# A change to a kernel

A Trainium2 kernel in Tile. Each change is traced through the code before it is run; then its result is given, and at the end why.

## The kernel

This version passes the check below. Lines that stand in the diff are not repeated here, as marked.

~~~python
from contextlib import ExitStack
import concourse.bass as bass
import concourse.tile as tile
from concourse import mybir
from concourse.bass import ts
from concourse.masks import make_identity
from concourse._compat import with_exitstack
F32 = mybir.dt.float32
AF = mybir.ActivationFunctionType
ALU = mybir.AluOpType
AX = mybir.AxisListType
PSUM = bass.MemoryType.PSUM
DRAM = bass.MemoryType.DRAM
P = 128
T = 512
NB = T // P
# ... lines 17 to 22 stand in the diff
def kernel_body(
    ctx: ExitStack,
    tc: tile.TileContext,
    x: bass.AP,
    w_in_t: bass.AP,
    w_conv: bass.AP,
    b_conv: bass.AP,
    w_dt_t: bass.AP,
    b_dt: bass.AP,
    w_bc_t: bass.AP,
    a_log: bass.AP,
    w_out_t: bass.AP,
    router_t: bass.AP,
    score_bias: bass.AP,
    gate_up_t: bass.AP,
    down_t: bass.AP,
    sh_gate_t: bass.AP,
    sh_up_t: bass.AP,
    sh_down_t: bass.AP,
    out: bass.AP,
):
    nc = tc.nc
    L, D = x.shape
    KD = D // P
    DI = w_dt_t.shape[0]
    M = DI // P
    NS = a_log.shape[1]
    TAPS = w_conv.shape[1]
    H = TAPS - 1
# ... lines 52 to 71 stand in the diff
        nc.vector.tensor_scalar_add(rstd, mv[:, :, 1], EPS)
        nc.scalar.activation(rstd, rstd, AF.Sqrt)
        nc.vector.reciprocal(rstd, rstd)
        for b, row in enumerate(rows):
# ... lines 76 to 81 stand in the diff
        p2 = c1.enter_context(tc.tile_pool(name="p2", bufs=2))
# ... lines 83 to 89 stand in the diff
            nc.sync.dma_start(t, x[ts(c, T), :].rearrange("(b p) d -> p b d", p=P))
            x_in[c] = t
        load_x(0)
        w_in = wp.tile([P, KD, 2 * DI], F32, tag="w_in", name="w_in")
        nc.sync.dma_start(w_in, w_in_t.rearrange("(k p) o -> p k o", p=P))
        wcv = wp.tile([P, M, TAPS], F32, tag="wcv", name="wcv")
        nc.sync.dma_start(wcv, w_conv.rearrange("(m p) k -> p m k", p=P))
        bcv = wp.tile([P, M], F32, tag="bcv", name="bcv")
        bdt = wp.tile([P, M], F32, tag="bdt", name="bdt")
        with nc.allow_non_contiguous_dma(reason="two small vectors"):
            nc.sync.dma_start(bcv, b_conv.rearrange("(m p) -> p m", p=P))
            nc.sync.dma_start(bdt, b_dt.rearrange("(m p) -> p m", p=P))
        w_bc = wp.tile([P, M, 2 * NS], F32, tag="w_bc", name="w_bc")
        nc.sync.dma_start(w_bc, w_bc_t.rearrange("(k p) o -> p k o", p=P))
        w_dt = wp.tile([P, M, DI], F32, tag="w_dt", name="w_dt")
        nc.sync.dma_start(w_dt, w_dt_t.rearrange("(k p) o -> p k o", p=P))
        aneg = wp.tile([P, M, NS], F32, tag="aneg", name="aneg")
        nc.sync.dma_start(aneg, a_log.rearrange("(m p) n -> p m n", p=P))
        w_out = wp.tile([P, M, D], F32, tag="w_out", name="w_out")
# ... lines 109 to 114 stand in the diff
        nc.vector.memset(hlast, 0.0)
        u_of, z_of, dt_of, bc_of, y_of = {}, {}, {}, {}, {}
        def front(c):
            xT = p1.tile([P, KD, T], F32, tag="xT", name=f"xT_{c}")
            u = p2.tile([P, M, T], F32, tag="u", name=f"u_{c}")
# ... lines 120 to 132 stand in the diff
                        )
                    nc.scalar.copy(xT[:, k, :], pt)
# ... lines 135 to 169 stand in the diff
                        start=(k == 0), stop=(k == M - 1),
                    )
                bc = p2.tile([2 * NS, T], F32, tag="bc", name=f"bc_{c}", bufs=1)
                nc.scalar.copy(bc, pb[: 2 * NS, :])
                bcd = dram.tile([2 * NS, T], F32, tag="bcd", name=f"bcd_{c}")
                nc.sync.dma_start(bcd, bc)
# ... lines 176 to 182 stand in the diff
                            start=(k == 0), stop=(k == M - 1),
                        )
                    nc.scalar.activation(
                        dt[:, m, :], pd, AF.Relu, bias=bdt[:, m : m + 1]
                    )
                    nc.scalar.activation(
                        e[:, m, :], pd, AF.Abs, bias=bdt[:, m : m + 1]
                    )
# ... lines 191 to 433 stand in the diff
    import concourse.tile as _tile
    from concourse import mybir as _mybir
    from concourse.bass_utils import run_bass_kernel_spmd as _run
    a = {k: np.asarray(v) for k, v in inputs.items()}
    x = a["L0_attn_x"]
    w_bc = np.stack([a["L0_attn_W_B"], a["L0_attn_W_C"]], axis=1)
    w_bc = w_bc.reshape(-1, w_bc.shape[-1])
    ins = {
        "x": x.reshape(-1, x.shape[-1]),
        "w_in_t": a["L0_attn_W_in"].T,
        "w_conv": a["L0_attn_W_conv"][:, 0, :],
        "b_conv": a["L0_attn_b_conv"],
        "w_dt_t": a["L0_attn_W_dt"].T,
        "b_dt": a["L0_attn_b_dt"],
        "w_bc_t": w_bc.T,
        "a_log": a["L0_attn_A_log"],
        "w_out_t": a["L0_attn_W_out"].T,
        "router_t": a["L0_ffn_router_weight"].T,
        "score_bias": a["L0_ffn_e_score_bias"],
        "gate_up_t": a["L0_ffn_gate_up_proj"].transpose(0, 2, 1),
        "down_t": a["L0_ffn_down_proj"].transpose(0, 2, 1),
        "sh_gate_t": a["L0_ffn_shared_gate_w"].T,
        "sh_up_t": a["L0_ffn_shared_up_w"].T,
        "sh_down_t": a["L0_ffn_shared_down_w"].T,
    }
    nc = _bacc.Bacc("TRN2", target_bir_lowering=False, num_devices=1)
    arrays, args = {}, []
    for name, v in ins.items():
        v = np.ascontiguousarray(v)
        arrays[f"in_{name}_dram"] = v
        args.append(
            nc.dram_tensor(
                f"in_{name}_dram", v.shape, _mybir.dt.from_np(v.dtype), kind="ExternalInput"
            ).ap()
        )
    shape = ins["x"].shape
    args.append(
        nc.dram_tensor(
            "out_0_dram", shape, _mybir.dt.from_np(np.dtype("float32")), kind="ExternalOutput"
        ).ap()
    )
    with _tile.TileContext(nc) as tc:
        kernel_body(tc, *args)
    r = _run(nc, [arrays], core_ids=[0])
    return r.results[0]["out_0_dram"].reshape(x.shape)
~~~

## The check

Each version is built for the chip and then run in the instruction-level simulator with its race detector on. The run must end, and the outputs must be finite and agree with the reference within bounds. A version can fail by a data race, a semaphore race, a deadlock, NaN or inf, wrong values, a read of memory that it has not written, or a refusal by the build. The simulator fills memory that was never written with NaN and refuses most reads of bytes that still belong to an earlier tile. Tile gives a tile its slot at its first write; tiles of one tag take their slots in the order in which the code first writes them, while other ready work may be reordered; a deadlock over slots is found when the kernel is built.

## Change 1, to the kernel above

~~~diff
--- before.py
+++ after.py
@@ -17,6 +17,8 @@
 EPS = 1e-5
 NORM_MIN = 1e-12
 TOP_K = 6
+BIG = 1073741824.0
+I32 = mybir.dt.int32
 PAD = -1.2345678e33
 GONE = -3.0e38
 @with_exitstack
@@ -52,20 +54,33 @@
     NC = L // T
     E = router_t.shape[1]
     IS = sh_gate_t.shape[1]
-    NG = 2
-    EG = 4
+    NSH = IS // P
+    ID = D
+    WT = D + 1
+    RW = WT + E
+    LANES = 2
+    SLOTS = L * TOP_K // P + E - 1
+    SLOTS += SLOTS % 2
+    DUMMY = float(SLOTS * P)
+    QC = -(-SLOTS // P)
+    full = [max(0, ((c + 1) * T * TOP_K // P - (E - 1)) // 2 * 2) for c in range(NC)]
+    full[NC - 1] = SLOTS
     const = ctx.enter_context(tc.tile_pool(name="const", bufs=1))
-    keep = ctx.enter_context(tc.tile_pool(name="keep", bufs=1))
-    stat = ctx.enter_context(tc.tile_pool(name="stat", bufs=2))
+    stat = ctx.enter_context(tc.tile_pool(name="stat", bufs=1))
+    q1 = ctx.enter_context(tc.tile_pool(name="q1", bufs=1))
+    q2 = ctx.enter_context(tc.tile_pool(name="q2", bufs=2))
     dram = ctx.enter_context(tc.tile_pool(name="dram", bufs=2, space=DRAM))
+    dr1 = ctx.enter_context(tc.tile_pool(name="dr1", bufs=1, space=DRAM))
+    ps_m = ctx.enter_context(tc.tile_pool(name="ps_m", bufs=2, space=PSUM))
+    def bank(name):
+        return ps_m.tile([P, T], F32, tag="mm", name=name)
     ident = const.tile([P, P], F32, tag="ident", name="ident")
     make_identity(nc, ident)
-    x1 = keep.tile([P, L // P, D], F32, tag="x1", name="x1")
     def layernorm(rows, name):
         n = len(rows)
         mv = stat.tile([P, n, 2], F32, tag="mv", name=f"mv_{name}")
         for b, row in enumerate(rows):
-            st = stat.tile([P, 6], F32, tag="bn", name=f"bn_{name}_{b}")
+            st = stat.tile([P, 6], F32, tag="bn", name=f"bn_{name}_{b}", bufs=2)
             nc.vector.bn_stats(st, row)
             nc.vector.bn_aggr(mv[:, b, :], st)
         rstd = stat.tile([P, n], F32, tag="rstd", name=f"rstd_{name}")
@@ -76,6 +91,382 @@
             nc.vector.tensor_scalar(
                 row, row, mv[:, b, 0:1], rstd[:, b : b + 1], ALU.subtract, ALU.mult
             )
+    def load_expert_constants():
+        nc.sync.dma_start(rw, router_t.rearrange("(k p) e -> p k e", p=P))
+        nc.sync.dma_start(sbias, score_bias.partition_broadcast(P))
+        nc.sync.dma_start(sg_w, sh_gate_t.rearrange("(k p) i -> p k i", p=P))
+        nc.sync.dma_start(su_w, sh_up_t.rearrange("(k p) i -> p k i", p=P))
+        nc.sync.dma_start(sd_w, sh_down_t.rearrange("(k p) d -> p k d", p=P))
+        nc.gpsimd.tensor_scalar_mul(sd_w, sd_w, 0.5)
+    rw = const.tile([P, KD, E], F32, tag="rw", name="rw")
+    sbias = const.tile([P, E], F32, tag="sbias", name="sbias")
+    sg_w = const.tile([P, KD, IS], F32, tag="sg_w", name="sg_w")
+    su_w = const.tile([P, KD, IS], F32, tag="su_w", name="su_w")
+    sd_w = const.tile([P, NSH, D], F32, tag="sd_w", name="sd_w")
+    ones = const.tile([P, P], F32, tag="ones", name="ones")
+    nc.vector.memset(ones, 1.0)
+    upto = const.tile([P, P], F32, tag="upto", name="upto")
+    nc.gpsimd.affine_select(
+        upto, ones, pattern=[[1, P]], compare_op=ALU.is_ge, fill=0.0,
+        base=0, channel_multiplier=-1,
+    )
+    rows_i = const.tile([P, L // P + 1], I32, tag="rows_i", name="rows_i")
+    nc.gpsimd.iota(rows_i, pattern=[[P, L // P + 1]], base=0, channel_multiplier=1)
+    place_i = const.tile([P, QC], I32, tag="place_i", name="place_i")
+    nc.gpsimd.iota(place_i, pattern=[[P * P, QC]], base=0, channel_multiplier=P)
+    place = const.tile([P, QC], F32, tag="place", name="place")
+    nc.vector.tensor_copy(place, place_i)
+    expert_i = const.tile([P, E], I32, tag="expert_i", name="expert_i")
+    nc.gpsimd.iota(expert_i, pattern=[[1, E]], base=0, channel_multiplier=0)
+    expert_no = const.tile([P, E], F32, tag="expert_no", name="expert_no")
+    nc.vector.tensor_copy(expert_no, expert_i)
+    blank = const.tile([P, RW], F32, tag="blank", name="blank")
+    nc.vector.memset(blank, 0.0)
+    nc.vector.tensor_copy(blank[:, ID : ID + 1].bitcast(I32), rows_i[:, L // P : L // P + 1])
+    run = const.tile([P, E], F32, tag="run", name="run")
+    given = const.tile([P, E], F32, tag="given", name="given")
+    done = const.tile([P, E], F32, tag="done", name="done")
+    opened = const.tile([P, E], F32, tag="opened", name="opened")
+    total = const.tile([P, 2], F32, tag="total", name="total")
+    lst = const.tile([P, 2, QC], F32, tag="lst", name="lst")
+    for t in (run, given, done, opened, total, lst):
+        nc.vector.memset(t, 0.0)
+    xs = dr1.tile([(SLOTS + 1) * P, RW], F32, tag="xs", name="xs")
+    acc = [dr1.tile([L + P, D], F32, tag=f"acc{i}", name=f"acc_{i}") for i in range(LANES)]
+    def blanked():
+        def rows(lo, hi):
+            def step():
+                nc.sync.dma_start(
+                    xs[lo * P : hi * P, :].rearrange("(j p) f -> p j f", p=P),
+                    blank.unsqueeze(1).to_broadcast([P, hi - lo, RW]),
+                )
+            return step
+        def sums(i):
+            def step():
+                lo = 0 if i else L // P
+                nc.sync.dma_start(
+                    acc[i][lo * P :, :].rearrange("(j p) f -> p j f", p=P),
+                    blank[:, :D].unsqueeze(1).to_broadcast([P, L // P + 1 - lo, D]),
+                )
+            return step
+        cuts = list(range(0, SLOTS, 28)) + [SLOTS + 1]
+        return [
+            *(rows(a, b) for a, b in zip(cuts[:-1], cuts[1:])),
+            *(sums(i) for i in range(LANES)),
+        ]
+    row_of, puts, adds = {}, [], []
+    def prepare(c):
+        row = row_of[c]
+        x1T = q1.tile([P, KD, T], F32, tag="x1T", name=f"x1T_{c}")
+        prob = stat.tile([P, NB, E], F32, tag="prob", name=f"prob_{c}")
+        mask = stat.tile([P, NB, E], F32, tag="mask", name=f"mask_{c}")
+        def transposed():
+            for k in range(KD):
+                pt = bank(f"pt_{c}_{k}")
+                for b in range(NB):
+                    nc.tensor.transpose(pt[:, ts(b, P)], row[:, b, ts(k, P)], ident)
+                nc.scalar.copy(x1T[:, k, :], pt)
+            nc.vector.tensor_copy(
+                row[:, :, ID : ID + 1].bitcast(I32),
+                rows_i[:, c * NB : (c + 1) * NB].unsqueeze(2),
+            )
+        def routed():
+            pr = bank(f"pr_{c}")
+            lg = pr[:, : NB * E].rearrange("p (b e) -> p b e", e=E)
+            for b in range(NB):
+                for k in range(KD):
+                    nc.tensor.matmul(
+                        lg[:, b, :], x1T[:, k, ts(b, P)], rw[:, k, :],
+                        start=(k == 0), stop=(k == KD - 1),
+                    )
+            mx = stat.tile([P, NB], F32, tag="mx", name=f"mx_{c}")
+            nc.vector.tensor_reduce(mx, lg, AX.X, ALU.max)
+            nc.vector.tensor_sub(
+                prob, lg, mx.unsqueeze(2).to_broadcast([P, NB, E])
+            )
+            nc.scalar.activation(prob, prob, AF.Exp)
+            sm = stat.tile([P, NB], F32, tag="sm", name=f"sm_{c}")
+            nc.vector.tensor_reduce(sm, prob, AX.X, ALU.add)
+            nc.vector.reciprocal(sm, sm)
+            nc.vector.tensor_mul(
+                prob, prob, sm.unsqueeze(2).to_broadcast([P, NB, E])
+            )
+        def picked():
+            score = stat.tile([P, NB, E + 2], F32, tag="score", name=f"score_{c}")
+            left = stat.tile([P, NB, E + 2], F32, tag="left", name=f"left_{c}")
+            top = stat.tile([P, NB, 8], F32, tag="top", name=f"top_{c}")
+            nc.vector.memset(score[:, :, E:], PAD)
+            nc.vector.tensor_add(
+                score[:, :, :E], prob, sbias.unsqueeze(1).to_broadcast([P, NB, E])
+            )
+            for b in range(NB):
+                nc.vector.max(top[:, b, :], score[:, b, :E])
+            nc.vector.memset(top[:, :, TOP_K:], PAD)
+            for b in range(NB):
+                nc.vector.match_replace(
+                    left[:, b, :], top[:, b, :], score[:, b, :], GONE
+                )
+            nc.vector.tensor_tensor(
+                mask, left[:, :, :E], score[:, :, :E], ALU.not_equal
+            )
+            nc.vector.tensor_mul(prob, mask, prob)
+            sm = stat.tile([P, NB], F32, tag="psm", name=f"psm_{c}")
+            nc.vector.tensor_reduce(sm, prob, AX.X, ALU.add)
+            nc.vector.tensor_scalar(sm, sm, NORM_MIN, 2.0, ALU.max, ALU.mult)
+            nc.vector.reciprocal(sm, sm)
+            nc.vector.tensor_mul(
+                row[:, :, WT:RW], prob, sm.unsqueeze(2).to_broadcast([P, NB, E])
+            )
+        at = stat.tile([P, NB, 8], I32, tag="at", name=f"at_{c}")
+        def sm_tile(what, shape=None):
+            return stat.tile(shape or [P, E], F32, tag=what, name=f"{what}_{c}")
+        def ranked():
+            before = sm_tile("before", [P, NB, E])
+            nc.vector.tensor_copy(before[:, 0, :], run)
+            for b in range(1, NB):
+                nc.vector.tensor_add(before[:, b, :], before[:, b - 1, :], mask[:, b - 1, :])
+            nc.vector.tensor_add(run, before[:, NB - 1, :], mask[:, NB - 1, :])
+            pk = bank(f"pk_{c}")
+            flat = pk[:, : NB * E]
+            nc.tensor.matmul(
+                flat, upto, mask.rearrange("p b e -> p (b e)"), start=True, stop=False
+            )
+            nc.tensor.matmul(
+                flat, ones, before.rearrange("p b e -> p (b e)"), start=False, stop=True
+            )
+            pc = bank(f"pc_{c}")
+            nc.tensor.matmul(pc[:, :E], ones, run, start=True, stop=True)
+            up, down = sm_tile("up"), sm_tile("down")
+            half = (P - 1) / 2.0
+            nc.vector.tensor_scalar(up, pc[:, :E], half, BIG, ALU.add, ALU.add)
+            nc.vector.tensor_scalar_add(up, up, -BIG)
+            if c < NC - 1:
+                nc.vector.tensor_scalar(down, pc[:, :E], -half, BIG, ALU.add, ALU.add)
+                nc.vector.tensor_scalar_add(down, down, -BIG)
+            else:
+                nc.vector.tensor_copy(down, up)
+            new, end, start = sm_tile("new"), sm_tile("end"), sm_tile("start")
+            nc.vector.tensor_sub(new, up, given)
+            nc.vector.tensor_tensor_scan(
+                end, ones[:, :E], new, total[:, 0:1], ALU.mult, ALU.add
+            )
+            nc.vector.tensor_sub(start, end, new)
+            off, delta = sm_tile("off"), sm_tile("delta")
+            nc.vector.tensor_sub(off, start, given)
+            nc.vector.scalar_tensor_tensor(
+                delta, opened, float(P), start, ALU.add, ALU.subtract
+            )
+            key = sm_tile("key", [P, NB, E])
+            pk3 = flat.rearrange("p (b e) -> p b e", e=E)
+            def wide(t):
+                return t.unsqueeze(1).to_broadcast([P, NB, E])
+            nc.vector.tensor_tensor(key, pk3, wide(given), ALU.is_le)
+            nc.vector.tensor_mul(key, key, wide(delta))
+            nc.vector.tensor_add(key, key, wide(off))
+            nc.vector.tensor_add(key, key, pk3)
+            nc.vector.tensor_mul(key, key, mask)
+            best = sm_tile("best", [P, NB, 8])
+            for b in range(NB):
+                nc.vector.max(best[:, b, :], key[:, b, :])
+            nc.vector.tensor_scalar_add(at, best, -1.0)
+            part, fin = sm_tile("part"), sm_tile("fin")
+            nc.vector.tensor_sub(part, given, done)
+            nc.vector.tensor_sub(fin, down, done)
+            fend, fstart = sm_tile("fend"), sm_tile("fstart")
+            nc.vector.tensor_tensor_scan(
+                fend, ones[:, :E], fin, total[:, 1:2], ALU.mult, ALU.add
+            )
+            nc.vector.tensor_sub(fstart, fend, fin)
+            base, first = sm_tile("base_e"), sm_tile("first")
+            nc.vector.tensor_sub(base, start, part)
+            nc.vector.scalar_tensor_tensor(
+                base, base, -DUMMY, fstart, ALU.add, ALU.subtract
+            )
+            nc.vector.scalar_tensor_tensor(first, part, 0.0, delta, ALU.is_gt, ALU.mult)
+            hot, one, val = (sm_tile(w, [P, QC, E]) for w in ("hot", "one", "val"))
+            for q in range(QC):
+                at_q = place[:, q : q + 1]
+                nc.vector.tensor_scalar(one[:, q, :], fend, at_q, None, ALU.is_le)
+                nc.vector.scalar_tensor_tensor(
+                    hot[:, q, :], fstart, at_q, one[:, q, :], ALU.is_le, ALU.subtract
+                )
+                nc.vector.scalar_tensor_tensor(
+                    one[:, q, :], fstart, at_q, hot[:, q, :], ALU.is_equal, ALU.mult
+                )
+                nc.vector.scalar_tensor_tensor(
+                    val[:, q, :], base, at_q, hot[:, q, :], ALU.add, ALU.mult
+                )
+            def wide_q(t):
+                return t.unsqueeze(1).to_broadcast([P, QC, E])
+            nc.vector.tensor_mul(one, one, wide_q(first))
+            nc.vector.tensor_add(val, val, one)
+            nc.vector.tensor_mul(hot, hot, wide_q(expert_no))
+            got = sm_tile("got", [P, 2, QC])
+            nc.vector.tensor_reduce(got[:, 0, :], val, AX.X, ALU.add)
+            nc.vector.tensor_reduce(got[:, 1, :], hot, AX.X, ALU.add)
+            nc.vector.tensor_add(lst, lst, got)
+            li = stat.tile([P, 2, QC], I32, tag="li", name=f"li_{c}")
+            nc.vector.tensor_scalar_add(li[:, 0, :], lst[:, 0, :], DUMMY)
+            nc.vector.tensor_copy(li[:, 1, :], lst[:, 1, :])
+            order = dram.tile([2, QC * P], I32, tag="order", name=f"order_{c}")
+            with nc.allow_non_contiguous_dma(reason="two short lists"):
+                nc.sync.dma_start(order.rearrange("v (q p) -> p v q", p=P), li)
+            order_of[c] = order
+            moved = sm_tile("moved")
+            nc.vector.scalar_tensor_tensor(
+                moved, end, -float(P), opened, ALU.add, ALU.subtract
+            )
+            nc.vector.scalar_tensor_tensor(moved, new, 0.0, moved, ALU.is_gt, ALU.mult)
+            nc.vector.tensor_add(opened, opened, moved)
+            nc.vector.tensor_copy(given, up)
+            nc.vector.tensor_copy(done, down)
+            nc.vector.tensor_copy(total[:, 0:1], end[:, E - 1 : E])
+            nc.vector.tensor_copy(total[:, 1:2], fend[:, E - 1 : E])
+        def put(b):
+            def step():
+                for k in range(TOP_K):
+                    i = nc.gpsimd.indirect_dma_start(
+                        out=xs,
+                        out_offset=bass.IndirectOffsetOnAxis(ap=at[:, b, k : k + 1], axis=0),
+                        in_=row[:, b, :],
+                        in_offset=None,
+                    )
+                    for j in puts:
+                        tc.declare_no_dep(i.ins, j, reason="rows of their own")
+                    puts.append(i.ins)
+            return step
+        hms = []
+        def shared(i):
+            def step():
+                pg = bank(f"spg_{c}_{i}")
+                for k in range(KD):
+                    nc.tensor.matmul(
+                        pg, sg_w[:, k, ts(i, P)], x1T[:, k, :],
+                        start=(k == 0), stop=(k == KD - 1),
+                    )
+                gt = q1.tile([P, T], F32, tag="sg", name=f"sg_{c}_{i}")
+                nc.scalar.activation(gt, pg, AF.Tanh, scale=0.5)
+                hm = q2.tile([P, T], F32, tag="shm", name=f"shm_{c}_{i}")
+                nc.vector.scalar_tensor_tensor(hm, gt, 1.0, pg, ALU.add, ALU.mult)
+                pu = bank(f"spu_{c}_{i}")
+                for k in range(KD):
+                    nc.tensor.matmul(
+                        pu, su_w[:, k, ts(i, P)], x1T[:, k, :],
+                        start=(k == 0), stop=(k == KD - 1),
+                    )
+                nc.vector.tensor_mul(hm, hm, pu)
+                hms.append(hm)
+            return step
+        def based():
+            base = q1.tile([P, NB, D], F32, tag="base", name=f"base_{c}")
+            for h in range(NB // 2):
+                po = bank(f"spo_{c}_{h}").rearrange("p (b d) -> p b d", d=D)
+                for b in range(2):
+                    for i in range(NSH):
+                        nc.tensor.matmul(
+                            po[:, b, :], hms[i][:, ts(2 * h + b, P)], sd_w[:, i, :],
+                            start=(i == 0), stop=(i == NSH - 1),
+                        )
+                nc.vector.tensor_add(
+                    base[:, 2 * h : 2 * h + 2, :], po, row[:, 2 * h : 2 * h + 2, :D]
+                )
+            i = nc.sync.dma_start(
+                acc[0][ts(c, T), :].rearrange("(b p) d -> p b d", p=P), base
+            )
+            for j in adds:
+                tc.declare_no_dep(i.ins, j, reason="rows of earlier chunks")
+        return [
+            transposed, routed, picked, ranked, *(put(b) for b in range(NB)),
+            *(shared(i) for i in range(NSH)), based,
+        ]
+    order_of, values = {}, {}
+    def loaded(c, j):
+        if (j - full[c - 1] if c else j) % 4 == 0:
+            n = min(4, full[c] - j)
+            v = [
+                nc.values_load_multi_w_load_instructions(
+                    order_of[c][w : w + 1, j : j + n],
+                    engines=[mybir.EngineType.SP], min_val=0, max_val=most,
+                    skip_runtime_bounds_check_because="the lists hold rows and experts",
+                )[1]
+                for w, most in enumerate((SLOTS * P, E - 1))
+            ]
+            for i in range(n):
+                values[j + i] = v[0][i], v[1][i]
+        xt = q2.tile([P, 2, D + 1], F32, tag="xt", name=f"xt_{j}")
+        wt = q2.tile([P, 2], F32, tag="wt", name=f"wt_{j}")
+        gu, dn = [], []
+        for i in range(2):
+            r, e = values[j + i]
+            rows = xs[bass.ds(r, P), :]
+            nc.sync.dma_start(xt[:, i, :], rows[:, : D + 1])
+            with nc.allow_non_contiguous_dma(reason="one weight a row"):
+                nc.sync.dma_start(wt[:, i : i + 1], xs[bass.ds(r, P), bass.ds(e + WT, 1)])
+            t = q2.tile([P, KD, 2 * P], F32, tag="gu", name=f"gu_{j + i}", bufs=4)
+            nc.sync.dma_start(
+                t, gate_up_t[bass.ds(e, 1), :, :].rearrange("o (k p) i -> p (o k) i", p=P)
+            )
+            gu.append(t)
+            t = q2.tile([P, D], F32, tag="dn", name=f"dn_{j + i}", bufs=4)
+            nc.sync.dma_start(t, down_t[bass.ds(e, 1), :, :].rearrange("o p d -> p (o d)"))
+            dn.append(t)
+        return xt, wt, gu, dn
+    def turned(j, xt):
+        pt = bank(f"pt_{j}")
+        pt4 = pt.rearrange("p (i k t) -> p i k t", i=2, k=KD)
+        for i in range(2):
+            for k in range(KD):
+                nc.tensor.transpose(pt4[:, i, k, :], xt[:, i, ts(k, P)], ident)
+        xT = q2.tile([P, 2, KD, P], F32, tag="xsT", name=f"xsT_{j}")
+        nc.scalar.copy(xT.rearrange("p i k t -> p (i k t)"), pt)
+        return xT
+    def middle(j, xT, gu):
+        pg = bank(f"pg_{j}").rearrange("p (h i t) -> p h i t", h=2, i=2)
+        for h in range(2):
+            for i in range(2):
+                for k in range(KD):
+                    nc.tensor.matmul(
+                        pg[:, h, i, :], gu[i][:, k, ts(h, P)], xT[:, i, k, :],
+                        start=(k == 0), stop=(k == KD - 1),
+                    )
+        gt = q2.tile([P, 2, P], F32, tag="gt", name=f"gt_{j}")
+        nc.scalar.activation(gt, pg[:, 0, :, :], AF.Tanh, scale=0.5)
+        hm = q2.tile([P, 2, P], F32, tag="hm", name=f"hm_{j}")
+        nc.vector.scalar_tensor_tensor(gt, gt, 1.0, pg[:, 0, :, :], ALU.add, ALU.mult)
+        nc.vector.tensor_mul(hm, gt, pg[:, 1, :, :])
+        return hm
+    def outer(j, hm, dn, wt, xt):
+        po = bank(f"po_{j}").rearrange("p (i d) -> p i d", i=2)
+        yt = q2.tile([P, 2, D], F32, tag="yt", name=f"yt_{j}")
+        for i in range(2):
+            nc.tensor.matmul(po[:, i, :], hm[:, i, :], dn[i], start=True, stop=True)
+        for i in range(2):
+            nc.scalar.mul(yt[:, i, :], po[:, i, :], wt[:, i : i + 1])
+            a = nc.gpsimd.indirect_dma_start(
+                out=acc[i % LANES],
+                out_offset=bass.IndirectOffsetOnAxis(
+                    ap=xt[:, i, ID : ID + 1].bitcast(I32), axis=0
+                ),
+                in_=yt[:, i, :],
+                in_offset=None,
+                compute_op=ALU.add,
+            )
+            adds.append(a.ins)
+    def tiles(c):
+        js = list(range(full[c - 1] if c else 0, full[c], 2))
+        st = {}
+        def stage(i):
+            def step():
+                if i < len(js):
+                    st[i] = loaded(c, js[i])
+                if 0 <= i - 1 < len(js):
+                    j, k = js[i - 1], i - 1
+                    xt, wt, gu, dn = st.pop(k)
+                    xT = turned(j, xt)
+                    hm = middle(j, xT, gu)
+                    outer(j, hm, dn, wt, xt)
+            return step
+        return [stage(i) for i in range(len(js) + 1)] if js else []
     with ExitStack() as c1:
         wp = c1.enter_context(tc.tile_pool(name="w1", bufs=1))
         p1 = c1.enter_context(tc.tile_pool(name="p1", bufs=1))
@@ -83,7 +474,6 @@
         p3 = c1.enter_context(tc.tile_pool(name="p3", bufs=3))
         ps_y = c1.enter_context(tc.tile_pool(name="ps_y", bufs=1, space=PSUM))
         ps_a = c1.enter_context(tc.tile_pool(name="ps_a", bufs=2, space=PSUM))
-        ps_m = c1.enter_context(tc.tile_pool(name="ps_m", bufs=2, space=PSUM))
         x_in = {}
         def load_x(c):
             t = p3.tile([P, NB, D], F32, tag="x", name=f"x_{c}")
@@ -109,6 +499,10 @@
         nc.sync.dma_start(w_out, w_out_t.rearrange("(k p) o -> p k o", p=P))
         nc.scalar.activation(aneg, aneg, AF.Exp)
         nc.vector.tensor_scalar_mul(aneg, aneg, -1.0)
+        taps = wp.tile([P, M, TAPS, P], F32, tag="taps", name="taps")
+        for m in range(M):
+            for k in range(TAPS):
+                nc.gpsimd.tensor_scalar_mul(taps[:, m, k, :], ident, wcv[:, m, k : k + 1])
         xin = wp.tile([P, M, H + T], F32, tag="xin", name="xin")
         nc.vector.memset(xin[:, :, T : T + H], 0.0)
         hlast = wp.tile([P, NS, M], F32, tag="hlast", name="hlast")
@@ -120,13 +514,12 @@
             z = p2.tile([P, M, T], F32, tag="z", name=f"z_{c}")
             dt = p2.tile([P, M, T], F32, tag="dt", name=f"dt_{c}")
             e = p1.tile([P, M, T], F32, tag="e", name=f"e_{c}")
-            ln = p1.tile([P, M, T], F32, tag="ln", name=f"ln_{c}")
             u_of[c], z_of[c], dt_of[c] = u, z, dt
             if c + 1 < NC:
                 load_x(c + 1)
             def transposed():
                 for k in range(KD):
-                    pt = ps_m.tile([P, T], F32, tag="mm", name=f"pxt_{c}_{k}")
+                    pt = bank(f"pxt_{c}_{k}")
                     for b in range(NB):
                         nc.tensor.transpose(
                             pt[:, ts(b, P)], x_in[c][:, b, ts(k, P)], ident
@@ -135,35 +528,35 @@
                 nc.gpsimd.tensor_copy(xin[:, :, 0:H], xin[:, :, T : T + H])
             def projected(m):
                 def step():
-                    px = ps_m.tile([P, T], F32, tag="mm", name=f"px_{c}_{m}")
+                    px = bank(f"px_{c}_{m}")
                     for k in range(KD):
                         nc.tensor.matmul(
                             px, w_in[:, k, ts(m, P)], xT[:, k, :],
                             start=(k == 0), stop=(k == KD - 1),
                         )
                     nc.scalar.copy(xin[:, m, H:], px)
-                    nc.scalar.activation(
-                        u[:, m, :], px, AF.Identity,
-                        bias=bcv[:, m : m + 1], scale=wcv[:, m, H : H + 1],
-                    )
-                    pz = ps_m.tile([P, T], F32, tag="mm", name=f"pz_{c}_{m}")
+                    pz = bank(f"pz_{c}_{m}")
                     for k in range(KD):
                         nc.tensor.matmul(
                             pz, w_in[:, k, ts(M + m, P)], xT[:, k, :],
                             start=(k == 0), stop=(k == KD - 1),
                         )
                     nc.scalar.copy(z[:, m, :], pz)
-                    for k in range(H):
-                        nc.vector.scalar_tensor_tensor(
-                            u[:, m, :], xin[:, m, k : k + T], wcv[:, m, k : k + 1],
-                            u[:, m, :], ALU.mult, ALU.add,
-                        )
+                    pv = bank(f"pv_{c}_{m}")
+                    for k in range(TAPS):
+                        nc.tensor.matmul(
+                            pv, taps[:, m, k, :], xin[:, m, k : k + T],
+                            start=(k == 0), stop=(k == TAPS - 1),
+                        )
+                    nc.scalar.activation(
+                        u[:, m, :], pv, AF.Identity, bias=bcv[:, m : m + 1]
+                    )
                 return step
             def gated():
                 nc.scalar.activation(u, u, AF.Silu)
                 nc.scalar.activation(z, z, AF.Silu)
             def b_and_c():
-                pb = ps_m.tile([P, T], F32, tag="mm", name=f"pb_{c}")
+                pb = bank(f"pb_{c}")
                 for k in range(M):
                     nc.tensor.matmul(
                         pb[: 2 * NS, :], w_bc[:, k, :], u[:, k, :],
@@ -176,7 +569,7 @@
                 bc_of[c] = bcd
             def stepped(m):
                 def step():
-                    pd = ps_m.tile([P, T], F32, tag="mm", name=f"pd_{c}_{m}")
+                    pd = bank(f"pd_{c}_{m}")
                     for k in range(M):
                         nc.tensor.matmul(
                             pd, w_dt[:, k, ts(m, P)], u[:, k, :],
@@ -191,243 +584,127 @@
                 return step
             def exponent():
                 nc.scalar.activation(e, e, AF.Exp, scale=-1.0)
+            def lost(m):
+                def step():
+                    w = p1.tile([P, T], F32, tag="w", name=f"w_{c}_{m}")
+                    nc.vector.tensor_scalar(
+                        w, e[:, m, :], 1.0, 1.0, ALU.add, ALU.subtract
+                    )
+                    nc.vector.tensor_sub(w, e[:, m, :], w)
+                    nc.vector.tensor_add(dt[:, m, :], dt[:, m, :], w)
+                return step
             def logarithm():
-                nc.scalar.activation(ln, e, AF.Ln, bias=1.0)
+                nc.scalar.activation(e, e, AF.Ln, bias=1.0)
             def softplus(m):
                 def step():
-                    w = p2.tile([P, T], F32, tag="w", name=f"w_{c}_{m}")
-                    nc.vector.tensor_scalar(
-                        w, e[:, m, :], 1.0, 1.0, ALU.add, ALU.subtract
-                    )
-                    nc.vector.tensor_sub(w, e[:, m, :], w)
-                    nc.vector.tensor_add(w, w, ln[:, m, :])
-                    nc.vector.tensor_add(dt[:, m, :], dt[:, m, :], w)
+                    nc.vector.tensor_add(dt[:, m, :], dt[:, m, :], e[:, m, :])
                     nc.vector.tensor_mul(u[:, m, :], u[:, m, :], dt[:, m, :])
                 return step
             return [
                 transposed, *(projected(m) for m in range(M)), gated, b_and_c,
-                *(stepped(m) for m in range(M)), exponent, logarithm,
+                *(stepped(m) for m in range(M)), exponent,
+                *(lost(m) for m in range(M)), logarithm,
                 *(softplus(m) for m in range(M)),
             ]
         def tail(c):
             z, y = z_of[c], y_of[c]
-            def projected(b):
+            row = q1.tile([P, NB, RW], F32, tag="row", name=f"row_{c}")
+            row_of[c] = row
+            def projected(h):
                 def step():
-                    row = x1[:, c * NB + b, :]
-                    po = ps_m.tile([P, T], F32, tag="mm", name=f"po_{c}_{b}")
-                    for k in range(M):
-                        nc.tensor.matmul(
-                            po[:, :D], z[:, k, ts(b, P)], w_out[:, k, :],
-                            start=(k == 0), stop=(k == M - 1),
-                        )
-                    nc.vector.tensor_add(row, po[:, :D], x_in[c][:, b, :])
+                    po = bank(f"px1_{c}_{h}").rearrange("p (b d) -> p b d", d=D)
+                    for b in range(2):
+                        for k in range(M):
+                            nc.tensor.matmul(
+                                po[:, b, :], z[:, k, ts(2 * h + b, P)], w_out[:, k, :],
+                                start=(k == 0), stop=(k == M - 1),
+                            )
+                    nc.vector.tensor_add(
+                        row[:, 2 * h : 2 * h + 2, :D], po, x_in[c][:, 2 * h : 2 * h + 2, :]
+                    )
                 return step
             def normalized():
-                layernorm([x1[:, c * NB + b, :] for b in range(NB)], f"a{c}")
+                layernorm([row[:, b, :D] for b in range(NB)], f"a{c}")
             for m in range(M):
                 nc.vector.tensor_mul(z[:, m, :], y[m], z[:, m, :])
-            return [*(projected(b) for b in range(NB)), normalized]
-        def scan(c, steps):
+            return [*(projected(h) for h in range(NB // 2)), normalized]
+        def scan(c, work):
             u, dt, bcd = u_of[c], dt_of[c], bc_of[c]
             y = [
                 ps_y.tile([P, T], F32, tag=f"y{m}", name=f"y_{c}_{m}") for m in range(M)
             ]
             y_of[c] = y
-            done = 0
+            work = sorted(work, key=lambda w: w[0])
+            done_ = 0
             for n in range(NS):
-                if n % NG == 0:
-                    bcb = p3.tile([P, 2 * NG, T], F32, tag="bcb", name=f"bcb_{c}_{n}")
-                    nc.sync.dma_start(
-                        bcb, bcd[2 * n : 2 * (n + NG), :].partition_broadcast(P)
-                    )
-                bn = bcb[:, 2 * (n % NG), :]
-                cn = bcb[:, 2 * (n % NG) + 1, :]
-                du = p2.tile([P, M, T], F32, tag="du", name=f"du_{c}_{n}")
-                nc.gpsimd.tensor_mul(
-                    du, u, bn.unsqueeze(1).to_broadcast([P, M, T])
-                )
-                for m in range(M):
-                    h = ps_a.tile([P, T], F32, tag="h", name=f"h_{c}_{n}_{m}")
-                    nc.scalar.activation(
-                        h, dt[:, m, :], AF.Exp, scale=aneg[:, m, n : n + 1]
-                    )
-                    nc.vector.tensor_tensor_scan(
-                        h, h, du[:, m, :], hlast[:, n, m : m + 1], ALU.mult, ALU.add
-                    )
-                    if c + 1 < NC:
-                        nc.scalar.copy(hlast[:, n, m : m + 1], h[:, T - 1 : T])
-                    hc = p2.tile([P, T], F32, tag="hc", name=f"hc_{c}_{n}_{m}", bufs=4)
-                    nc.vector.tensor_mul(hc, h, cn)
-                    nc.tensor.matmul(
-                        y[m], ident, hc, start=(n == 0), stop=(n == NS - 1)
-                    )
-                upto = len(steps) * (n + 1) // NS
-                for step in steps[done:upto]:
-                    step()
-                done = upto
+                bcb = p3.tile([P, 2, T], F32, tag="bcb", name=f"bcb_{c}_{n}")
+                nc.sync.dma_start(bcb, bcd[2 * n : 2 * n + 2, :].partition_broadcast(P))
+                bn, cn = bcb[:, 0, :], bcb[:, 1, :]
+                for g in range(M // 2):
+                    du = p2.tile([P, 2, T], F32, tag="du", name=f"du_{c}_{n}_{g}")
+                    nc.gpsimd.tensor_mul(
+                        du, u[:, 2 * g : 2 * g + 2, :],
+                        bn.unsqueeze(1).to_broadcast([P, 2, T]),
+                    )
+                    for i in range(2):
+                        m = 2 * g + i
+                        h = ps_a.tile([P, T], F32, tag="h", name=f"h_{c}_{n}_{m}")
+                        nc.scalar.activation(
+                            h, dt[:, m, :], AF.Exp, scale=aneg[:, m, n : n + 1]
+                        )
+                        nc.vector.tensor_tensor_scan(
+                            h, h, du[:, i, :], hlast[:, n, m : m + 1], ALU.mult, ALU.add
+                        )
+                        if c + 1 < NC:
+                            nc.scalar.copy(hlast[:, n, m : m + 1], h[:, T - 1 : T])
+                        hc = p3.tile([P, T], F32, tag="hc", name=f"hc_{c}_{n}_{m}")
+                        nc.vector.tensor_mul(hc, h, cn)
+                        nc.tensor.matmul(
+                            y[m], ident, hc, start=(n == 0), stop=(n == NS - 1)
+                        )
+                    now = (2 * n + g + 1) / (2.0 * NS)
+                    while done_ < len(work) and work[done_][0] < now:
+                        work[done_][1]()
+                        done_ += 1
+            for _, step in work[done_:]:
+                step()
+        def spread(steps, lo, hi):
+            return [(lo + (hi - lo) * i / len(steps), s) for i, s in enumerate(steps)]
         for step in front(0):
             step()
-        behind = []
+        load_expert_constants()
         for c in range(NC):
-            ahead = front(c + 1) if c + 1 < NC else []
-            scan(c, behind + ahead)
-            behind = tail(c)
-        for step in behind:
+            work = []
+            if c == 0:
+                work += spread(blanked(), 0.0, 0.9)
+            else:
+                work += spread(tail(c - 1), 0.0, 0.08)
+                work += spread(prepare(c - 1), 0.08, 0.4)
+                if full[c - 1]:
+                    work += spread(tiles(c - 1), 0.4, 1.0)
+            if c + 1 < NC:
+                work += spread(front(c + 1), 0.15, 0.95)
+            scan(c, work)
+        for step in tail(NC - 1):
             step()
-    wp = ctx.enter_context(tc.tile_pool(name="w2", bufs=1))
-    p2 = ctx.enter_context(tc.tile_pool(name="q2", bufs=2))
-    p3 = ctx.enter_context(tc.tile_pool(name="q3", bufs=3))
-    ps_o = ctx.enter_context(tc.tile_pool(name="ps_o", bufs=1, space=PSUM))
-    ps_g = ctx.enter_context(tc.tile_pool(name="ps_g", bufs=4, space=PSUM))
-    rw = wp.tile([P, KD, E], F32, tag="rw", name="rw")
-    nc.sync.dma_start(rw, router_t.rearrange("(k p) e -> p k e", p=P))
-    sbias = wp.tile([P, E], F32, tag="sbias", name="sbias")
-    nc.sync.dma_start(sbias, score_bias.partition_broadcast(P))
-    sg_w = wp.tile([P, KD, IS], F32, tag="sg_w", name="sg_w")
-    nc.sync.dma_start(sg_w, sh_gate_t.rearrange("(k p) i -> p k i", p=P))
-    su_w = wp.tile([P, KD, IS], F32, tag="su_w", name="su_w")
-    nc.sync.dma_start(su_w, sh_up_t.rearrange("(k p) i -> p k i", p=P))
-    sd_w = wp.tile([P, IS // P, D], F32, tag="sd_w", name="sd_w")
-    nc.sync.dma_start(sd_w, sh_down_t.rearrange("(k p) d -> p k d", p=P))
-    gu_w, dn_w = [], []
-    x1T_of, cmb_of = {}, {}
-    def prepare(c):
-        x1T = p2.tile([P, KD, T], F32, tag="x1T", name=f"x1T_{c}")
-        x1T_of[c] = x1T
-        prob = stat.tile([P, NB, E], F32, tag="prob", name=f"prob_{c}")
-        pick = stat.tile([P, NB, E], F32, tag="pick", name=f"pick_{c}")
-        def transposed():
-            for k in range(KD):
-                pt = ps_g.tile([P, T], F32, tag="g", name=f"pt_{c}_{k}")
-                for b in range(NB):
-                    nc.tensor.transpose(
-                        pt[:, ts(b, P)], x1[:, c * NB + b, ts(k, P)], ident
-                    )
-                nc.vector.tensor_copy(x1T[:, k, :], pt)
-        def routed():
-            pr = ps_g.tile([P, T], F32, tag="g", name=f"pr_{c}")
-            lg = pr[:, : NB * E].rearrange("p (b e) -> p b e", e=E)
-            for b in range(NB):
-                for k in range(KD):
-                    nc.tensor.matmul(
-                        lg[:, b, :], x1T[:, k, ts(b, P)], rw[:, k, :],
-                        start=(k == 0), stop=(k == KD - 1),
-                    )
-            mx = stat.tile([P, NB], F32, tag="mx", name=f"mx_{c}")
-            nc.vector.tensor_reduce(mx, lg, AX.X, ALU.max)
-            nc.vector.tensor_sub(
-                prob, lg, mx.unsqueeze(2).to_broadcast([P, NB, E])
-            )
-            nc.scalar.activation(prob, prob, AF.Exp)
-            sm = stat.tile([P, NB], F32, tag="sm", name=f"sm_{c}")
-            nc.vector.tensor_reduce(sm, prob, AX.X, ALU.add)
-            nc.vector.reciprocal(sm, sm)
-            nc.vector.tensor_mul(
-                prob, prob, sm.unsqueeze(2).to_broadcast([P, NB, E])
-            )
-        def picked():
-            score = stat.tile([P, NB, E + 2], F32, tag="score", name=f"score_{c}")
-            left = stat.tile([P, NB, E + 2], F32, tag="left", name=f"left_{c}")
-            top = stat.tile([P, NB, 8], F32, tag="top", name=f"top_{c}")
-            nc.gpsimd.memset(score[:, :, E:], PAD)
-            nc.vector.tensor_add(
-                score[:, :, :E], prob, sbias.unsqueeze(1).to_broadcast([P, NB, E])
-            )
-            for b in range(NB):
-                nc.vector.max(top[:, b, :], score[:, b, :E])
-            nc.vector.memset(top[:, :, TOP_K:], PAD)
-            for b in range(NB):
-                nc.vector.match_replace(
-                    left[:, b, :], top[:, b, :], score[:, b, :], GONE
-                )
-            nc.vector.tensor_tensor(
-                pick, left[:, :, :E], score[:, :, :E], ALU.not_equal
-            )
-            nc.vector.tensor_mul(pick, pick, prob)
-            sm = stat.tile([P, NB], F32, tag="sm", name=f"psm_{c}")
-            nc.vector.tensor_reduce(sm, pick, AX.X, ALU.add)
-            nc.vector.tensor_scalar_max(sm, sm, NORM_MIN)
-            nc.vector.reciprocal(sm, sm)
-            nc.vector.tensor_mul(
-                pick, pick, sm.unsqueeze(2).to_broadcast([P, NB, E])
-            )
-        def spread():
-            pc = ps_g.tile([P, T], F32, tag="g", name=f"pc_{c}")
-            for b in range(NB):
-                nc.tensor.transpose(pc[:E, ts(b, P)], pick[:, b, :], ident)
-            ct = p2.tile([E, T], F32, tag="ct", name=f"ct_{c}", bufs=1)
-            nc.vector.tensor_copy(ct, pc[:E, :])
-            cd = dram.tile([E, T], F32, tag="cd", name=f"cd_{c}")
-            nc.sync.dma_start(cd, ct)
-            cmb_of[c] = cd
-        return [transposed, routed, picked, spread]
-    steps = prepare(0)
-    for step in steps:
+        for step in prepare(NC - 1):
+            step()
+        rest = tiles(NC - 1)
+        for step in rest[:2]:
+            step()
+    for step in rest[2:]:
         step()
-    for e in range(E):
-        t = wp.tile([P, KD, 2 * P], F32, tag=f"gu{e}", name=f"gu_{e}")
-        nc.sync.dma_start(t, gate_up_t[e].rearrange("(k p) i -> p k i", p=P))
-        gu_w.append(t)
-        t = wp.tile([P, D], F32, tag=f"dn{e}", name=f"dn_{e}")
-        nc.sync.dma_start(t, down_t[e])
-        dn_w.append(t)
-    NSH = IS // P
-    acc_of, wide = {}, {}
-    def first(c, i):
-        x1T = x1T_of[c]
-        pg = ps_g.tile([P, T], F32, tag="g", name=f"pg_{c}_{i}")
-        pu = ps_g.tile([P, T], F32, tag="g", name=f"pu_{c}_{i}")
-        e = i - NSH
-        for k in range(KD):
-            w = sg_w[:, k, ts(i, P)] if e < 0 else gu_w[e][:, k, :P]
-            nc.tensor.matmul(pg, w, x1T[:, k, :], start=(k == 0), stop=(k == KD - 1))
-        for k in range(KD):
-            w = su_w[:, k, ts(i, P)] if e < 0 else gu_w[e][:, k, P:]
-            nc.tensor.matmul(pu, w, x1T[:, k, :], start=(k == 0), stop=(k == KD - 1))
-        g = p3.tile([P, T], F32, tag="g", name=f"g_{c}_{i}")
-        nc.scalar.activation(g, pg, AF.Silu)
-        hm = p3.tile([P, T], F32, tag="hm", name=f"hm_{c}_{i}")
-        if e >= 0:
-            if e % EG == 0:
-                cb = p3.tile([P, EG, T], F32, tag="cb", name=f"cb_{c}_{e}", bufs=2)
-                nc.sync.dma_start(cb, cmb_of[c][e : e + EG, :].partition_broadcast(P))
-                wide[0] = cb
-            nc.gpsimd.tensor_mul(g, g, wide[0][:, e % EG, :])
-        nc.vector.tensor_mul(hm, g, pu)
-        return hm
-    def second(c, i, hm):
-        w = sd_w[:, i, :] if i < NSH else dn_w[i - NSH]
-        if i == 0:
-            acc_of[c] = [
-                ps_o.tile([P, D], F32, tag=f"o{b}", name=f"o_{c}_{b}") for b in range(NB)
-            ]
-        for b in range(NB):
-            nc.tensor.matmul(
-                acc_of[c][b], hm[:, ts(b, P)], w,
-                start=(i == 0), stop=(i == NSH + E - 1),
-            )
-    def finish(c):
-        o = p2.tile([P, NB, D], F32, tag="out", name=f"out_{c}")
-        for b in range(NB):
-            nc.vector.tensor_add(o[:, b, :], acc_of[c][b], x1[:, c * NB + b, :])
-        layernorm([o[:, b, :] for b in range(NB)], f"f{c}")
-        nc.sync.dma_start(out[ts(c, T), :].rearrange("(b p) d -> p b d", p=P), o)
-    held = None
+    f2 = ctx.enter_context(tc.tile_pool(name="f2", bufs=3))
     for c in range(NC):
-        ahead = prepare(c + 1) if c + 1 < NC else []
-        for i in range(NSH + E):
-            hm = first(c, i)
-            if held is not None:
-                second(*held)
-                if held[1] == NSH + E - 1:
-                    finish(held[0])
-            held = (c, i, hm)
-            if i >= 8 and i % 4 == 0 and ahead:
-                ahead.pop(0)()
-        for step in ahead:
-            step()
-    second(*held)
-    finish(held[0])
+        o = []
+        for i in range(LANES):
+            t = f2.tile([P, NB, D], F32, tag=f"out{i}", name=f"out_{c}_{i}")
+            nc.sync.dma_start(t, acc[i][ts(c, T), :].rearrange("(b p) d -> p b d", p=P))
+            o.append(t)
+        for t in o[1:]:
+            nc.gpsimd.tensor_add(o[0], o[0], t)
+        layernorm([o[0][:, b, :] for b in range(NB)], f"f{c}")
+        nc.sync.dma_start(out[ts(c, T), :].rearrange("(b p) d -> p b d", p=P), o[0])
 def kernel(**inputs):
     import numpy as np
     import concourse.bacc as _bacc
~~~

### Trace

1. Hunks, in order.
- Constants: BIG = 2^30, slot counts, `full`. Pools `stat` (now bufs=1), `q1`, `q2`, `dr1`; `ps_m` moves to the outer scope.
- Expert block: DRAM tiles `xs`, `acc0`, `acc1`; new `prepare`, `loaded`, `turned`, `middle`, `outer`, `tiles`.
- Front: the convolution moves to TensorE through `taps`; `ln` goes away, `lost` is added.
- Tail: writes `row` instead of `x1`, two blocks to a bank.
- Scan: `du` in halves, `bcb` per state, work placed by fractions.
- The dense expert phase goes; a final sum over `acc` follows.

2. Shapes. `rearrange("p (b d) -> p b d", d=D)` of 512 columns, sliced by two blocks, suggests D = 256, KD = 2. `gate_up` has 256 columns and `down_t[e]` 128 rows. With M = 4, PSUM is y0..y3 (4 banks), `h` (2) and `mm` (2): 8 banks. E, L, IS and NS are not printed.

3. Space, with M = 4, IS = 256, E = 32 as a trial. Weights about 37 KiB, p1 14, p2 58, p3 30, const about 10, stat about 5, q1 about 15, q2 about 32: about 201 of 208 KiB. The Trainium skill's SBUF page gives about 208 usable. It fits on these sizes; `f2` opens after `c1` has closed.

4. Do groups that share a bank destroy each other? In `middle`, h, i, k run with k innermost, so each group ends before the next `start`. By the Trainium skill's PSUM page a first matmul clears bits over the bank but leaves data, so finished columns stay. In `ranked`, `pk` and `pc` hold the two banks; `key` reads `pk3` without needing a third. Closed.

5. Convolution. `xin` columns 0..H-1 receive the earlier T..T+H-1, H.. receive `px`. Tap k reads `xin[:, m, k : k + T]` with a diagonal of wcv[k], TAPS matmuls into `pv`, then the bias. The former code added the same products. `lost` reads e before `logarithm` overwrites it; the sum relu + (e - ((e+1)-1)) + ln(1+e) is unchanged apart from order. Correct.

6. Slots. `xt` has two buffers: stage i loads i, then consumes i-1. `gu` and `dn` have four, two per pair, two pairs live. `x` has three: x_{c+2} is written only after `tail(c-1)` has read x_{c-1}, which is traced later but needs nothing from that load. `shm` has two and `based` needs all NSH; this holds with NSH ≤ 2, and IS stands in no printed line. z_{c+1} is first written from 0.15 on, after the tail steps below 0.08.

7. Who writes `row` before `put` reads all RW columns? Columns 0..D-1 by tail, column D by the index copy in `transposed`, D+1.. by `picked`. `xs`: `cuts` run from 0 to SLOTS + 1, so all rows are blanked in scan 0. `acc[1]` is zeroed whole; `acc[0]` gets rows from L by `sums(0)` and token rows by `based`. All are written.

8. Do the undeclared orders race? `put` drops dependencies only against other puts. Its rows: rank + off, with `(rank <= given) * delta` selecting the open tile, minus 1. For a first token: rank 1, given 0, start 0 gives row 0. Different (token, expert) pairs get different rows. The reads of `xs` keep their dependencies on puts and blanks. `based` drops those against earlier adds; those land in rows of earlier chunks or, for blanks, in L + p. `based` writes rows c*T..c*T+T-1. Adds among themselves stay ordered, and one tile names each token once. The DMA page's warning about repeated indices is met, since blanks carry a different L + p per partition.

9. Rounding by BIG. At 2^30 and above the fp32 spacing is 128. `up`: count 0 gives 63.5, rounded to 0; 1 gives 64.5, to 128; 128 gives 191.5, to 128; 129 gives 192.5, to 256. A ceiling. `down`: 128 gives 64.5, to 128; 255 gives 191.5, to 128; 127 gives 63.5, to 0.

10. Is `down` right for small counts? Below 2^30 the spacing is 64. Count 0 gives 2^30 - 63.5, which rounds to 2^30 - 64: `down` = -64. Count 31 gives -32.5, also -64; count 32 gives -31.5, to 0. So an expert with at most 31 tokens at the end of a chunk before the last has fin = -64, and the list positions of later experts shift by half a tile. A tile would then be read 64 rows off. This is a true weakness, finite wrong values.

11. Is it met? After chunk 0 there are 512 * 6 = 3072 picks. The old code kept 3 KiB per expert resident, so E is bounded near 60; with E = 32 the mean is 96, with 16 it is 192. With balanced random routing the spread is about 9 around 96, and 31 is far off. A strong `score_bias` could starve an expert; its size is not printed. After chunk 1 the mean doubles. The last chunk sets `down` to `up`.

12. Lists. With E = 32, L = 2048: SLOTS = 96 + 31 = 127, made 128; QC = 1; `full` = 0, 16, 40, 128. A full tile: base + at = start - part - DUMMY; `first` adds delta for the open tile, giving opened - DUMMY; `li` adds DUMMY back. Unfilled places name the blank slot with expert 0. At least 16 tiles are finished after chunk 1, since 48 minus at most 31 partials leaves 17. In `loaded` groups of four cover each range.

13. Scale of the gated values. Shared: (tanh(x/2)+1)*x*up, halved in `sd_w`. Routed: the weight is prob / (2 * sum), the half again. `wt` reads column e + WT of the row. `nc.scalar.mul` reads PSUM and writes SBUF; GpSimd touches only SBUF or DRAM in `tensor_add`, `iota` and the indirect DMAs. Integer indices move as raw bits by DMA; the VectorE copies are int32 to int32, below 2^24. All legal.

14. Weighing. No certain failure on every schedule was found. The riskiest access is the dynamic read `xs[bass.ds(r, P), :]`, closed by the blank writes, the kept dependency on puts and the list arithmetic of step 12. The remaining threat is step 10, which needs an expert with fewer than 32 picks; step 11 makes that unlikely on balanced routing. The forecast is a pass, with wrong values as the main alternative.

Verdict before the run: it passes the check (chance of passing: 66 in 100).

### Result

The version read memory that it had not written, or went out of bounds.

~~~text
OOBError: RegAP byte_offset=4293931520 out of bounds for memref xs_113 with byte size max_offset=33292800
~~~

## Trying a fix

Step 10's `down` = -64: negative `fin` makes `hot` negative, so `lst` sums signed rows. 4293931520 is 2^32 - 1035776; 33292800 likely means 225 tiles of 1156-byte rows, hence row -896 at `xs[bass.ds(r, P), :]`. `down` needs a floor of zero.

~~~diff
--- before.py
+++ after.py
@@ -243,5 +243,5 @@
             if c < NC - 1:
                 nc.vector.tensor_scalar(down, pc[:, :E], -half, BIG, ALU.add, ALU.add)
-                nc.vector.tensor_scalar_add(down, down, -BIG)
+                nc.vector.tensor_scalar(down, down, -BIG, 0.0, ALU.add, ALU.max)
             else:
                 nc.vector.tensor_copy(down, up)
~~~

Counts 0 to 31 now give `down` = 0, as counts 32 to 127 already did, so `fin` is never negative, `fstart` stays on multiples of 128 and each place is filled once. `up` never goes below 2^30 and needs no floor. No tile or instruction is added. The remaining risk is a race or wrong values in the expert tiles, which the first fault stopped short of; a pass is likelier. Chance of passing: 85 in 100.

The patched version passed the check.

The run confirms that a floor of zero on `down` removes the bad row and lets the program pass the check; the patched version was not run on a chip. It cures the fault and gives up no overlap and no part of the change. The run does not show which terms summed to -896. Negative `fin` does not make `hot` negative everywhere: `hot` is -1 only at a listed place from `fend` up to, but not including, `fstart`, so with `fin` = -64 it needs an `fstart` that is itself off the multiples of 128. In the forecast, "each place is filled once" should be at most once: places past the last `fend` stay unfilled and name the blank slot.

## Why change 1 failed

fp32 spacing halves below a power of two, so rounding through BIG = 2^30 has step 128 only for sums at or above it; a negative argument can then land off the multiples of 128, as those below -32 do here, and a floor or a constant off that edge prevents it. Before the change no computed row was an address: `gu_w[e]` came from a static loop. A chip would likely compute the same row, since the Trainium skill gives VectorE fp32 arithmetic; what its DMA would then do is not shown.

The trace in hindsight. Step 10 found the real fault but called it "finite wrong values", assuming a tile "64 rows off" stays inside `xs`. Following `fin` = -64 through `base`, `part` and `lst` would have shown that nothing keeps the row nonnegative: for an expert with `opened` = 0 and `part` = 192 whose `fstart` falls on a listed place, the term for its first listed tile is `opened` - 64 = -64, and the bounds check is skipped. Step 10 also gave `fin` = -64 for any chunk before the last; it holds only while `done` is 0, since afterwards `done` is -64 too.

Step 11 dismissed it on "balanced random routing", though, as it says itself, a strong `score_bias` could starve an expert, and no line guarantees 32 picks. Step 12 then checked only well-behaved lists, and step 14 called the read closed by that arithmetic, against step 10.

Step 12's sizes were a trial: the message's size fits L = 4096, SLOTS = 224, QC = 2, not 2048, 128, 1. `full` still starts 0, 16, 40, so the first lists are loaded after chunk 1, before the last chunk sets `down` to `up`. Step 13's "the VectorE copies are int32 to int32" holds for the row numbers only: the copies into `place`, `expert_no` and `li` convert between int32 and fp32, which is harmless for whole numbers below 2^24.

To carry over. When a kernel rounds by adding and subtracting a large constant, check the fp32 spacing on both sides of it for the smallest and negative arguments. If the result feeds a dynamic address, follow the bad value to that address rather than relying on typical data.
